# A change to a kernel

A Trainium2 kernel in raw Bass. Each change is traced through the code before it is run; then its result is given, and at the end why.

## The inputs

The reference program's inputs, by name, type and shape:

~~~text
x: float32 [6250, 256]
src: int32 [200000]
dst: int32 [200000]
L0_gnn_W_P_w: float32 [256, 128]
L0_gnn_W_P_b: float32 [128]
L0_gnn_W_pos: float32 [1, 128]
L0_gnn_q1: float32 [128, 128]
L0_gnn_k1: float32 [128, 128]
L0_gnn_v1: float32 [128, 128]
L0_gnn_ln1_s: float32 [128]
L0_gnn_ln1_b: float32 [128]
L0_gnn_q2: float32 [128, 128]
L0_gnn_k2: float32 [128, 128]
L0_gnn_v2: float32 [128, 128]
L0_gnn_ln2_s: float32 [128]
L0_gnn_ln2_b: float32 [128]
L0_gnn_inv_w: float32 [128, 256]
L0_gnn_inv_b: float32 [256]
L0_mix_w_norm1: float32 [256]
L0_mix_w_qkv: float32 [256, 768]
L0_mix_w_out: float32 [256, 256]
L0_mix_b_out: float32 [256]
L0_mix_w_norm2: float32 [256]
L0_ffn_W_gat: float32 [256, 16]
L0_ffn_att_src: float32 [4, 4]
L0_ffn_att_dst: float32 [4, 4]
L0_ffn_b_gat: float32 [16]
L0_ffn_ln_gamma: float32 [16]
L0_ffn_ln_beta: float32 [16]
L0_ffn_W1: float32 [4, 256, 512]
L0_ffn_b1: float32 [4, 512]
L0_ffn_W2: float32 [4, 512, 256]
L0_ffn_b2: float32 [4, 256]
L0_ffn_edge_index: int32 [2, 131072]
~~~

## The kernel

This version passes the check below. Parts that the changes do not touch are left out, as marked.

~~~python
from contextlib import ExitStack, contextmanager
import numpy as np
import concourse.bass as bass
from concourse import mybir
ALU = mybir.AluOpType
ACT = mybir.ActivationFunctionType
AX = mybir.AxisListType.X
AXY = mybir.AxisListType.XY
F32 = mybir.dt.float32
BF16 = mybir.dt.bfloat16
F16 = mybir.dt.float16
I32 = mybir.dt.int32
LANES = 128
PAIR = 2
NODE_TILE = 125
WIDTH = 20
BLOCK = 2 * WIDTH
BUCKETS = 50
# ... lines 19 to 22 left out
GROUP = 4
SLOTS = 4
# ... lines 25 to 66 left out
def sem_set(nc, ctx, prefix, names):
    handles = ctx.enter_context(semaphores(nc, [f"{prefix}_{n}" for n in names]))
    return dict(zip(names, handles))
NODES = 6250
BLANK_STEP = 15
def constants(nc, ctx):
    def sb(name, shape, dt=F32):
        return ctx.enter_context(nc.sbuf_tensor(name, shape, dt))
# ... lines 75 to 77 left out
    c.node_no = sb("node_no", [LANES, GROUP, NODE_TILE])
# ... lines 79 to 129 left out
    s.prev, s.same, s.before = (sb(n, [LANES, GROUPS]) for n in ("prev", "same", "before"))
# ... lines 131 to 172 left out
def sort_edges(nc, c, s, g):
    p, n, blocks = g.parts, g.groups, g.blocks
    rows = SPANS * LANES
    with ExitStack() as st:
        def sb(name, shape, dt=F32):
            return st.enter_context(nc.sbuf_tensor(f"{g.name}_{name}", shape, dt))
        def psum(name, banks):
            return st.enter_context(nc.psum_tensor(f"{g.name}_{name}", [LANES, 512 * banks], F32))
# ... lines 181 to 185 left out
        hot = sb("hot", [LANES, 2, 2, BUCKETS, WIDTH], F16)
# ... lines 187 to 209 left out
        ps_a, ps_b, ps_c = psum("ps_a", 2), psum("ps_b", 2), psum("ps_c", 1)
        ps_perm = [psum(f"ps_perm{h}", 1) for h in range(2)]
        m = sem_set(nc, st, g.name, SORT_SEMS)
# ... lines 213 to 217 left out
        def _(sp):
# ... lines 219 to 224 left out
            sp.dma_start(g.table.rearrange("(p q l) -> p q l", p=LANES, l=LANES),
                         s.zeros[:].unsqueeze(1).broadcast_to([LANES, g.chunks, LANES])).then_inc(m["cleared"], 16)
            words = BLANK_STEP * g.source.shape[1]
            pieces = 2 * BLANK_STEP
            sp.dma_start(g.source[NODES:NODES + BLANK_STEP * LANES].rearrange("(p k) d -> p (k d)", p=LANES)
                         .rearrange("p (q l) -> p q l", q=pieces),
                         s.zeros[:, 0:words // pieces].unsqueeze(1).broadcast_to([LANES, pieces, words // pieces]))\
# ... lines 232 to 236 left out
            for k in range(blocks):
                wait(sp, m["ranked"], 2 * (k - 1))
                sp.dma_start(hot[p:p + 2, k % 2].rearrange("d g b w -> d g (b w)"),
# ... lines 240 to 244 left out
        def one_hot(dve, k, done):
            wait(dve, m["counted"] if done == k else m["ranked"], k - 1 if done == k else 2 * (k - 1))
            dve.tensor_tensor(hot[0:p, k % 2], s.bucket_no[0:p].unsqueeze(1).broadcast_to([p, 2, BUCKETS, WIDTH]),
                              bucket[:, 2 * k:2 * k + 2].unsqueeze(2).broadcast_to([p, 2, BUCKETS, WIDTH]),
                              ALU.is_equal).then_inc(m["one_hots"], 1)
        @block.vector
        def _(dve):
# ... lines 252 to 264 left out
            for k in range(blocks):
                one_hot(dve, k, k)
# ... lines 267 to 302 left out
            chain(dve.tensor_tensor(base_i[:], counts[:], shift[:].unsqueeze(2).broadcast_to([n, BUCKETS, WIDTH]),
# ... lines 304 to 331 left out
            one_hot(dve, 0, -1)
            one_hot(dve, 1, -1)
            dve.wait_ge(m["dests"], 1)
            dests = ps_c[:, 0:blocks * SPANS * 2].rearrange("r (k a d) -> r d k a", a=SPANS, d=2)
            chain(dve.tensor_tensor(low_dest[:], dests[:, 1], s.row_start[:].unsqueeze(1)
                                    .broadcast_to([LANES, blocks, SPANS]), ALU.add))
# ... lines 338 to 343 left out
            for i in range(blocks + 2):
# ... lines 345 to 361 left out
                if 0 <= i - 1 < blocks:
                    wait(dve, m["permuted"], i - 2)
                    dve.wait_ge(m["low16"], i)
                    dve.tensor_tensor(hot_low[:, q], s.low_no[0:p],
                                      low[:, q].unsqueeze(1).broadcast_to([p, LANES, BLOCK]), ALU.is_equal)
                    dve.wait_ge(m["slot16"], i)
                    wait(dve, m["hot"], i - 1)
                    chain(dve.tensor_tensor(hot_slot[:], s.slot_no[0:p],
                                            slot[:, q].unsqueeze(1).broadcast_to([p, SLOTS_F, BLOCK]), ALU.is_equal))
# ... lines 371 to 376 left out
                if i + 2 < blocks:
                    one_hot(dve, i + 2, -1)
                if 0 <= i - 1 < blocks:
                    dve.tensor_tensor(moves[:, q], hot_slot[:].unsqueeze(1).broadcast_to([p, 2, SLOTS_F, BLOCK]),
                                      digits[:, :, i - 1].unsqueeze(2).broadcast_to([p, 2, SLOTS_F, BLOCK]), ALU.mult)\
                        .then_inc(m["hot"], 1)
        @block.scalar
        def _(act):
            for k in range(blocks):
                act.wait_ge(m["low"], k + 1)
                wait(act, m["hot"], k - 1)
                act.copy(low[:, k % 2], low_i[:, k % 2]).then_inc(m["low16"], 1)
                act.wait_ge(m["slot"], k + 1)
                act.copy(slot[:, k % 2], slot_i[:, k % 2]).then_inc(m["slot16"], 1)
        @block.tensor
        def _(pe):
            for k in range(blocks):
                pe.wait_ge(m["one_hots"], k + 1)
                for h in range(2):
                    at_col = GROUPS - 1 - (2 * k + h)
                    for a in range(2):
                        ins = pe.matmul(ps_a[0:n, a * 512:a * 512 + HALF * WIDTH], s.pick[0:p, at_col:at_col + n],
                                        hot[0:p, k % 2, h, a * HALF:(a + 1) * HALF, :], start=k + h == 0,
# ... lines 400 to 422 left out
            def permute(k):
                pe.wait_ge(m["hot"], k + 1)
# ... lines 425 to 429 left out
            for k in range(blocks):
                pe.wait_ge(m["one_hots"], blocks + k + 1)
                pe.wait_ge(base_in[k % 2], 16 * (k // 2 + 1))
                for h in range(2):
                    wait(pe, m["reduced"], 2 * (k - 1) + h + 1)
                    for a in range(2):
                        out = ps_rank[h][0:p, a * 512:a * 512 + HALF * WIDTH]
                        ins = pe.matmul(out, s.rank[0:p + 2, 0:p], hot[0:p + 2, k % 2, h, a * HALF:(a + 1) * HALF, :],
# ... lines 438 to 465 left out
def unpack(nc, st, c, g, also=None):
# ... lines 467 to 470 left out
    with ExitStack() as us:
# ... lines 472 to 474 left out
        ps = [us.enter_context(nc.psum_tensor(f"{g.name}_ps_un{h}", [LANES, 512], F32)) for h in range(2)]
        row_i = us.enter_context(nc.sbuf_tensor(f"{g.name}_row_i", [LANES, g.chunks, LANES], I32))
        row16 = us.enter_context(nc.sbuf_tensor(f"{g.name}_row16", [LANES, g.chunks, LANES], BF16))
        m = sem_set(nc, us, f"{g.name}_un", ["lists_in", "turned", "steps", "taken", "row_ready", "rows_out"])
# ... lines 479 to 522 left out
def wait(eng, sem, value):
    if not isinstance(value, int) or value > 0:
        eng.wait_ge(sem, value)
def pipeline(eng, total, slots, parts):
    lags = [lag for lag, _ in parts]
    def step(round_, offset):
        for lag, part in parts:
            n = offset + lag
            if isinstance(round_, int) and not 0 <= round_ * slots + n < total:
# ... lines 532 to 534 left out
    rounds = (total - max(lags)) // slots
# ... lines 536 to 540 left out
    for s in range(rounds * slots, total - min(lags)):
        step(0, s)
def edge_steps(eng, total, parts, beside=None, last=0):
    lags = [lag for lag, _ in parts]
    for n in range(-max(lags), max(total - min(lags), last)):
        for lag, part in parts:
            k = n + lag
            if 0 <= k < total:
                part(k, k // SLOTS, k % SLOTS)
        if beside is not None:
            beside(n)
def node_steps(eng, total, parts):
    pipeline(eng, total, 2, parts)
# ... lines 554 to 574 left out
def load_local(sp, g, local, sems, used, beside=None, last=0):
    def part(k, r, j):
        wait(sp, used, (k - SLOTS) + 1)
        sp.nop(nofuse=True)
        sp.dma_start(local[:, j], g.loc_rows[bass.ds(k * GROUP * LANES, GROUP * LANES)].partition_broadcast(LANES))\
            .then_inc(sems["local_in"][j], 16)
    edge_steps(sp, g.edge_tiles // GROUP, [(0, part)], beside, last)
def own_tile(g, k):
    return g.loc[:, bass.ds(k * GROUP, GROUP)].unsqueeze(2).broadcast_to([LANES, GROUP, NODE_TILE])
def gather_rows(pool, g, rows, source, gathered, used, also=None):
    for k in range(g.edge_tiles // GROUP):
# ... lines 586 to 589 left out
        for e in range(GROUP):
            t = k * GROUP + e
# ... lines 592 to 594 left out
HEADS, HEAD = 8, 16
D = HEADS * HEAD
SUMS = D + HEADS
def attend(nc, c, name, g, qs, kv, acc, beside):
    with ExitStack() as st:
        def sb(n, shape, dt=F32):
            return st.enter_context(nc.sbuf_tensor(f"{name}_{n}", shape, dt))
        def psum(n):
            return [st.enter_context(nc.psum_tensor(f"{name}_{n}{h}", [LANES, 512], F32)) for h in range(2)]
        kv_e = sb("kv_e", [LANES, SLOTS, GROUP, 2 * D])
        hot = sb("hot", [LANES, SLOTS, GROUP, NODE_TILE])
        hot_t = sb("hot_t", [NODE_TILE, 2, GROUP * LANES])
        local = sb("local", [LANES, SLOTS, GROUP * LANES], BF16)
        prod = sb("prod", [LANES, GROUP * D])
        dots_sb = sb("dots", [LANES, 2, GROUP * HEADS])
        clipped = sb("clipped", [LANES, 2, GROUP * HEADS])
# ... lines 611 to 622 stand in the diff
        def _(sp):
            sp.dma_start(tile_of[:], g.pair_tile.rearrange("(a n) -> a n", a=1)).then_inc(m["tiles_in"], 16)
            side.sync(sp)
            load_local(sp, g, local, m, m["near_hots"], lambda n: side.load(sp, n), side.last)
        @block.gpsimd
        def _(pool):
            gather_rows(pool, g, lambda j, e: kv_e[:, j, e, :], kv, m["gathered"], used=m["weighted"])
        @block.tensor
        def _(pe):
            pe.wait_ge(m["tiles_in"], 16)
            numbers = TileNumbers(nc, pe, tile_of, g)
            def fetch_q(k, r, j):
                pe.wait_ge(m["near_hots"], k + 1)
                wait(pe, m["prods"], k - 1)
                for p in range(per):
                    t = numbers.of(k * per + p)
                    for e in range(PAIR * p, PAIR * (p + 1)):
                        ins = pe.matmul(ps_q[j % 2][:, e * D:(e + 1) * D], hot_t[:, j % 2, e * LANES:(e + 1) * LANES],
                                        at(qs, t), start=True, stop=True)
                ins.then_inc(m["q_ready"], 1)
# ... lines 643 to 648 stand in the diff
                    for e in range(PAIR):
                        ins = pe.matmul(ps_sum[j % 2][0:NODE_TILE, p * 256:p * 256 + SUMS],
                                        hot[:, j, PAIR * p + e, :], vals[:, j % 2, PAIR * p + e, :],
                                        start=e == 0, stop=e == PAIR - 1)
                ins.then_inc(m["summed"], 1)
            edge_steps(pe, total, [(-2, add_up), (1, fetch_q)], lambda n: side.tensor(pe, n), side.last)
        @block.scalar
# ... lines 656 to 665 stand in the diff
            dve.wait_ge(m["tiles_in"], 16)
            numbers = TileNumbers(nc, dve, tile_of, g)
            def dots(k, r, j):
                dve.wait_ge(m["q_ready"], k + 1)
                dve.wait_ge(m["gathered"][j], (r + 1) * (16 * GROUP))
                wait(dve, m["dots"], k)
                dve.tensor_tensor(prod[:].rearrange("p (e d) -> p e d", e=GROUP),
# ... lines 673 to 680 stand in the diff
                dve.wait_ge(m["local_in"][j], (r + 1) * 16)
                wait(dve, m["q_ready"], k - 1)
                dve.tensor_scalar(hot_t[:, j % 2, :], local[0:NODE_TILE, j], c.lane_no[0:NODE_TILE, :], None, ALU.is_equal)\
                    .then_inc(m["near_hots"], 1)
            def sum_dots(k, r, j):
                dve.wait_ge(m["prods"], k + 1)
                wait(dve, m["clips"], k - 1)
                dve.tensor_reduce(dots_sb[:, j % 2, :], prod[:].rearrange("p (h d) -> p h d", d=HEAD),
# ... lines 689 to 697 stand in the diff
                wait(dve, m["exps"], k - 1)
                dve.tensor_scalar(clipped[:, j % 2, :], dots_sb[:, j % 2, :], -10.0, 10.0, ALU.max, ALU.min)\
                    .then_inc(m["clips"], 1)
            def add_sums(k, r, j):
                dve.wait_ge(m["summed"], k + 1)
                for p in range(per):
                    a = at(acc, numbers.of(k * per + p))
                    wait(dve, m["added"], 2 * k + p)
                    dve.tensor_tensor(a, a, ps_sum[j % 2][0:NODE_TILE, p * 256:p * 256 + SUMS], ALU.add)\
                        .then_inc(m["added"], 1)
                numbers.load((k + 1) * per)
            edge_steps(dve, total, [(0, dots), (2, near_hot), (0, sum_dots), (-1, weigh), (0, clip), (1, one_hot),
                                    (-2, add_sums)], lambda n: side.vector(dve, n), side.last)
GIN = 256
KC = GIN // LANES
TILE_ROWS = "(t p) d -> p t d"
TURNED = 4
def over(row, tiles):
    return row.unsqueeze(1).broadcast_to([row.shape[0], tiles, row.shape[1]])
def each(value, width):
    return value.unsqueeze(2).broadcast_to([value.shape[0], value.shape[1], width])
def load_row(q, tensor, row, sem):
    q.dma_start(tensor, row.partition_broadcast(tensor.shape[0])).then_inc(sem, 16)
MIX_PACE, MIX_BATCH, MIX_RING = 8, 5, 7
class Keys:
    def __init__(self, nc, c, ins, st, tiles, x_turned, ratio, key_values, key_sums):
        def sb(n, shape):
            return st.enter_context(nc.sbuf_tensor(f"keys_{n}", shape, F32))
        def psum(n):
            return st.enter_context(nc.psum_tensor(f"keys_{n}", [LANES, 512], F32))
# ... lines 728 to 733 left out
        self.ps_kv, self.ps_sum = psum("ps_kv"), [psum(f"ps_sum{ch}") for ch in range(KC)]
        self.m = sem_set(nc, st, "keys", ["w_in", "w_ready", "kv_ps", "k_copied", "v_copied", "k_min", "k_exped",
                                          "k_ready", "summed", "values"])
# ... lines 737 to 753 left out
    def vector(self, dve, n):
# ... lines 755 to 767 left out
        if t is not None:
            dve.wait_ge(m["k_exped"], t + 1)
            wait(dve, m["summed"], t)
            dve.scalar_tensor_tensor(out=self.k[:], in0=self.k_raw[:], scalar=0.0, in1=self.k_exp[:],
                                     op0=ALU.max, op1=ALU.add).then_inc(m["k_ready"], 1)
        if n == MIX_PACE * (self.tiles - 1) + 14:
            dve.wait_ge(m["summed"], self.tiles)
            for ch in range(KC):
                dve.tensor_tensor(self.key_values[:, ch, :], self.ps_sum[ch][:, 0:LANES], self.c.same_head[:], ALU.mult)
                dve.tensor_scalar(self.key_sums[:, ch, :], self.c.same_head[:], self.ps_sum[ch][:, LANES:LANES + 1],
                                  None, ALU.mult).then_inc(m["values"], 1)
            dve.wait_ge(m["values"], KC)
    def tensor(self, pe, n):
# ... lines 781 to 792 left out
        if t is not None:
            pe.wait_ge(m["k_ready"], t + 1)
            pe.wait_ge(m["v_copied"], t + 1)
            for ch in range(KC):
                sum_of = pe.matmul(self.ps_sum[ch][:, 0:LANES + 1], self.k[:, ch * LANES:(ch + 1) * LANES],
                                   self.v[:, ch, :], start=t == 0, stop=t == self.tiles - 1)
            sum_of.then_inc(m["summed"], 1)
    def scalar(self, act, n):
        m = self.m
        t = self.tile_at(n, 7)
        if t is not None:
# ... lines 804 to 807 left out
            wait(act, m["summed"], t)
# ... lines 809 to 812 left out
        if t is not None:
            act.wait_ge(m["k_min"], t + 1)
            act.activation(self.k_exp[:], self.k_exp[:], ACT.Exp).then_inc(m["k_exped"], 1)
class Mix:
    def __init__(self, nc, c, ins, st, X, mean, rstd, mean_rstd, mix_rstd, key_values, key_sums):
        def sb(n, shape, dt=F32):
            return st.enter_context(nc.sbuf_tensor(f"mix_{n}", shape, dt))
        def psum(n):
            return st.enter_context(nc.psum_tensor(f"mix_{n}", [LANES, 512], F32))
        self.c, self.ins, self.X, self.tiles, self.two = c, ins, X, X.shape[1], KC * NODE_TILE
        self.mean, self.rstd, self.mean_rstd, self.mix_rstd = mean, rstd, mean_rstd, mix_rstd
        self.key_values, self.key_sums = key_values, key_sums
        self.wq, self.wo = sb("wq", [LANES, KC, GIN]), sb("wo", [LANES, KC, GIN])
        self.w1 = sb("w1", [LANES, KC])
        self.b, self.w2 = sb("b", [1, GIN]), sb("w2", [NODE_TILE, GIN])
        self.xr = sb("xr", [NODE_TILE, GIN])
        self.xT = sb("xT", [LANES, KC, NODE_TILE])
        self.q_raw, self.q, self.den, self.o = (sb(n, [LANES, self.two]) for n in ("q_raw", "q", "den", "o"))
        self.H = sb("H", [NODE_TILE, MIX_RING, GIN])
# ... lines 832 to 838 stand in the diff
                                         "finished"])
        self.last = MIX_PACE * (self.tiles - 1) + 21 + MIX_BATCH
    def tile_at(self, n, offset):
        t, late = divmod(n - offset, MIX_PACE)
        return t if late == 0 and 0 <= t < self.tiles else None
    def batch_at(self, n, offset):
        t = self.tile_at(n, offset)
        return t // MIX_BATCH if t is not None and t % MIX_BATCH == MIX_BATCH - 1 else None
    def sync(self, sp):
        m, ins = self.m, self.ins
        sp.dma_start(self.wq[:], ins["L0_mix_w_qkv"][:, 0:GIN].rearrange("(c p) n -> p c n", p=LANES))\
            .then_inc(m["w_in"], 16)
# ... lines 851 to 858 left out
    def vector(self, dve, n):
        m, X, two = self.m, self.X, self.two
# ... lines 861 to 872 left out
        if t is not None:
            dve.wait_ge(m["q_copied"], t + 1)
# ... lines 875 to 877 left out
        if t is not None:
            dve.wait_ge(m["q_exped"], t + 1)
            dve.scalar_tensor_tensor(out=self.q[:], in0=self.q_raw[:], scalar=0.0, in1=self.q[:],
                                     op0=ALU.max, op1=ALU.add).then_inc(m["q_ready"], 1)
        t = self.tile_at(n, 11)
        if t is not None:
            dve.wait_ge(m["o_ps"], t + 1)
            wait(dve, m["o_ready"], t)
            dve.tensor_scalar(self.den[:], self.ps_o[:, two:2 * two], 1e-6, None, ALU.add).then_inc(m["den"], 1)
# ... lines 887 to 891 left out
        if t is not None:
            dve.wait_ge(m["inverse"], t + 1)
            wait(dve, m["h_ps"], t)
            dve.tensor_tensor(self.o[:], self.ps_o[:, 0:two], self.den[:], ALU.mult).then_inc(m["o_ready"], 1)
        t = self.tile_at(n, 15)
        if t is not None:
# ... lines 898 to 900 left out
            dve.tensor_tensor(h, h, self.ps_h[0:NODE_TILE, 0:GIN], ALU.add).then_inc(m["h_out"], 1)
# ... lines 902 to 925 left out
                dve.wait_ge(m["shifted"], t + 1)
                dve.tensor_tensor(X[:, t], X[:, t], self.scaled[:], ALU.add).then_inc(m["finished"], 1)
        for i in range(MIX_BATCH):
            b = self.batch_at(n, 20 + i)
            if b is not None:
                t = b * MIX_BATCH + i
                dve.wait_ge(m["roots"], b + 1)
                wait(dve, m["finished"], t)
                dve.scalar_tensor_tensor(out=self.scaled[:], in0=self.H[:, t % MIX_RING], scalar=at2(self.ms, t),
                                         in1=self.w2[:], op0=ALU.mult, op1=ALU.mult).then_inc(m["scaled"], 1)
    def tensor(self, pe, n):
        m, two = self.m, self.two
        t = self.tile_at(n, 3)
        if t is not None:
            pe.wait_ge(m["normed"], t + 1)
            wait(pe, m["turned_sb"], t)
            for ch in range(KC):
                turn = pe.transpose(self.ps_t[:, ch * NODE_TILE:(ch + 1) * NODE_TILE],
                                    self.xr[:, ch * LANES:(ch + 1) * LANES], self.c.ident[0:NODE_TILE, 0:NODE_TILE])
            turn.then_inc(m["turned"], 1)
        t = self.tile_at(n, 5)
        if t is not None:
            pe.wait_ge(m["w_ready"], 2)
            pe.wait_ge(m["turned_sb"], t + 1)
            wait(pe, m["q_copied"], t)
            for d in range(KC):
                for ch in range(KC):
                    q_of = pe.matmul(self.ps_q[:, d * NODE_TILE:(d + 1) * NODE_TILE],
                                     self.wq[:, ch, d * LANES:(d + 1) * LANES], self.xT[:, ch, :], start=ch == 0,
                                     stop=ch == KC - 1)
            q_of.then_inc(m["q_ps"], 1)
        t = self.tile_at(n, 10)
        if t is not None:
            pe.wait_ge(m["q_ready"], t + 1)
            wait(pe, m["o_ready"], t)
            for table, side in ((self.key_values, 0), (self.key_sums, two)):
                for ch in range(KC):
                    a = side + ch * NODE_TILE
                    out_of = pe.matmul(self.ps_o[:, a:a + NODE_TILE], table[:, ch, :],
# ... lines 965 to 967 left out
        if t is not None:
            pe.wait_ge(m["o_ready"], t + 1)
            wait(pe, m["h_out"], t)
            pe.matmul(self.ps_h[0:NODE_TILE, 0:GIN], self.c.ones[0:1, 0:NODE_TILE], self.b[:], start=True, stop=False)
            for ch in range(KC):
                h_of = pe.matmul(self.ps_h[0:NODE_TILE, 0:GIN], self.o[:, ch * NODE_TILE:(ch + 1) * NODE_TILE],
                                 self.wo[:, ch, :], start=False, stop=ch == KC - 1)
            h_of.then_inc(m["h_ps"], 1)
    def scalar(self, act, n):
        m = self.m
        t = self.tile_at(n, 4)
        if t is not None:
            act.wait_ge(m["turned"], t + 1)
            wait(act, m["q_ps"], t)
            act.copy(self.xT[:], self.ps_t[:, 0:self.two].rearrange("p (c n) -> p c n", c=KC))\
                .then_inc(m["turned_sb"], 1)
        t = self.tile_at(n, 6)
        if t is not None:
            act.wait_ge(m["q_ps"], t + 1)
            wait(act, m["q_ready"], t)
            act.copy(self.q_raw[:], self.ps_q[:, 0:self.two]).then_inc(m["q_copied"], 1)
        t = self.tile_at(n, 8)
        if t is not None:
            act.wait_ge(m["q_min"], t + 1)
            act.activation(self.q[:], self.q[:], ACT.Exp).then_inc(m["q_exped"], 1)
# ... lines 993 to 1006 left out
FH, EXPERTS = 4, 4
FE = FH * EXPERTS
# ... lines 1009 to 1021 left out
def enter(nc, c, ins, x_in, X, E, qs, kv, acc, mean, rstd, mean_rstd, mix_rstd, ratio, x_turned):
# ... lines 1023 to 1025 left out
    with ExitStack() as st:
        def sb(n, shape, dt=F32):
            return st.enter_context(nc.sbuf_tensor(f"enter_{n}", shape, dt))
        def psum(n):
            return [st.enter_context(nc.psum_tensor(f"enter_{n}{h}", [LANES, 512], F32)) for h in range(2)]
# ... lines 1031 to 1040 left out
        ps_e = psum("ps_e")
        ps_t, ps_p = (st.enter_context(nc.psum_tensor(f"enter_{n}", [LANES, 512], F32)) for n in ("ps_t", "ps_p"))
        m = sem_set(nc, st, "enter", ["w_in", "w_ready", "cleared", "chain", "var_ready", "std_ready", "ms_ready",
                                      "root_ready", "scales", "normed", "turned", "turned_sb", "projected", "e_out",
                                      "et_out", "qkv", "q_copied", "kv_copied"])
# ... lines 1046 to 1048 left out
        turned_ps = ps_t[:, 0:KC * NODE_TILE]
# ... lines 1050 to 1169 left out
        def _(act):
# ... lines 1171 to 1180 left out
            def copy_turned(t, h):
# ... lines 1182 to 1184 left out
                act.copy(xT[:, t % TURNED], turned_ps.rearrange("p (c n) -> p c n", c=KC)).then_inc(m["turned_sb"], 1)
            def copy_kv(t, h):
                act.wait_ge(m["qkv"], t + 1)
                act.copy(qs[:, t], ps_p[0:NODE_TILE, 0:D]).then_inc(m["q_copied"], 1)
                wait(act, stored[h], t // 2 * 32)
                act.nop(nofuse=True)
                act.copy(kv_sb[:, h, :], ps_p[0:NODE_TILE, D:3 * D]).then_inc(m["kv_copied"], 1)
# ... lines 1192 to 1206 left out
            act.wait_ge(m["q_copied"], tiles)
class Norm:
    def __init__(self, nc, c, name, st, acc, E, scale, shift):
# ... lines 1210 to 1215 left out
        self.m = sem_set(nc, st, name, ["w_in", "var_ready", "root_ready", "normed"])
# ... lines 1217 to 1219 left out
    def vector(self, dve, chain, i):
        m, a = self.m, slice(i * CHUNK, (i + 1) * CHUNK)
        E, mean, var = self.E[:, a], self.mean[:, a], self.var[:, a]
        sums, weights = self.acc[:, a, 0:D], self.acc[:, a, D:SUMS]
        heads = sums.rearrange("p t (h d) -> p t h d", d=HEAD)
        chain(dve.tensor_scalar(weights, weights, 1e-8, None, ALU.add))
        chain(dve.reciprocal(weights, weights))
        chain(dve.tensor_tensor(heads, heads, weights.unsqueeze(3).broadcast_to([NODE_TILE, CHUNK, HEADS, HEAD]),
# ... lines 1228 to 1236 left out
        chain(dve.tensor_tensor(E, E, over(self.s[:], CHUNK), ALU.mult))
# ... lines 1238 to 1240 left out
        dve.tensor_tensor(E, E, over(self.b[:], CHUNK), ALU.add).then_inc(m["normed"], 1)
# ... lines 1242 to 1246 left out
def between(nc, c, ins, acc, E, qs, kv):
    tiles = E.shape[1]
    chunks = tiles // CHUNK
    with ExitStack() as st:
        def sb(n, shape, dt=F32):
            return st.enter_context(nc.sbuf_tensor(f"between_{n}", shape, dt))
        def psum(n):
            return [st.enter_context(nc.psum_tensor(f"between_{n}{h}", [LANES, 512], F32)) for h in range(2)]
# ... lines 1255 to 1258 left out
        ps_t, ps_p = psum("ps_t"), psum("ps_p")
        m = sem_set(nc, st, "between", ["w_in", "chain", "cleared", "turned", "turned_sb", "qkv", "q_copied",
# ... lines 1261 to 1287 left out
        def _(pe):
            pe.wait_ge(m["w_in"], 48)
            def turn(t, h):
                pe.wait_ge(normal.m["normed"], t // CHUNK + 1)
                wait(pe, m["turned_sb"], t - 1)
                pe.transpose(ps_t[h][:, 0:NODE_TILE], E[:, t, :], c.ident[0:NODE_TILE, 0:NODE_TILE])\
# ... lines 1294 to 1305 left out
        def _(act):
            def copy_turned(t, h):
                act.wait_ge(m["turned"], t + 1)
                wait(act, m["qkv"], t - 1)
                act.copy(ET[:, h, :], ps_t[h][:, 0:NODE_TILE]).then_inc(m["turned_sb"], 1)
            def copy_qkv(t, h):
                act.wait_ge(m["qkv"], t + 1)
                act.copy(qs[:, t], ps_p[h][0:NODE_TILE, 0:D]).then_inc(m["q_copied"], 1)
                wait(act, stored[h], t // 2 * 32)
                act.nop(nofuse=True)
                act.copy(kv_sb[:, h, :], ps_p[h][0:NODE_TILE, D:3 * D]).then_inc(m["kv_copied"], 1)
# ... lines 1317 to 1324 left out
            act.wait_ge(m["q_copied"], tiles)
def leave(nc, c, ins, acc, E, X, mean, rstd, row, a_dst, best, table, x_rows, x_turned, layer, rows_stored):
    tiles = E.shape[1]
    chunks = tiles // CHUNK
    with ExitStack() as st:
        def sb(n, shape, dt=F32):
            return st.enter_context(nc.sbuf_tensor(f"leave_{n}", shape, dt))
        def psum(n):
            return [st.enter_context(nc.psum_tensor(f"leave_{n}{h}", [LANES, 512], F32)) for h in range(2)]
# ... lines 1334 to 1344 left out
        ps_t, ps_x, ps_u, ps_h = psum("ps_t"), psum("ps_x"), psum("ps_u"), psum("ps_h")
        m = sem_set(nc, st, "leave", ["w_in", "chain", "turned", "turned_sb", "x_ps", "added", "var_ready",
# ... lines 1347 to 1372 left out
        def _(pe):
# ... lines 1374 to 1379 left out
            def times_inv(t, h):
                pe.wait_ge(m["turned_sb"], t + 1)
                wait(pe, m["added"], t - 1)
# ... lines 1383 to 1410 left out
        def _(act):
            def copy_turned(t, h):
                act.wait_ge(m["turned"], t + 1)
                wait(act, m["x_ps"], t - 1)
                act.copy(ET[:, h, :], ps_t[h][:, 0:NODE_TILE]).then_inc(m["turned_sb"], 1)
# ... lines 1416 to 1426 left out
            def h_out(t, h):
                act.wait_ge(m["h_ps"], t + 1)
                act.copy(row[:, t, 0:FE], ps_h[h][0:NODE_TILE, 0:FE]).then_inc(m["h_out"], 1)
# ... lines 1430 to 1447 left out
        def _(dve):
            chain = Chain(dve, m["chain"])
            normal.vector(dve, chain, 0)
            for i in range(chunks):
                a = slice(i * CHUNK, (i + 1) * CHUNK)
                for t in range(i * CHUNK, (i + 1) * CHUNK + 1):
                    if t < (i + 1) * CHUNK:
                        dve.wait_ge(m["x_ps"], t + 1)
                        dve.tensor_tensor(X[:, t], X[:, t], ps_x[t % 2][0:NODE_TILE, 0:GIN], ALU.add)\
                            .then_inc(m["added"], 1)
                    if t > i * CHUNK:
                        dve.wait_ge(m["added"], t)
# ... lines 1460 to 1483 left out
def neighbour_max(nc, c, g, table, best, src_sb, layer, rows_stored):
    with ExitStack() as st:
        def sb(n, shape, dt=F32):
            return st.enter_context(nc.sbuf_tensor(f"max_{n}", shape, dt))
        def psum(n, count, dt=F32):
            return [st.enter_context(nc.psum_tensor(f"max_{n}{h}", [LANES, 2048 // (4 if dt == F32 else 2)], dt))
                    for h in range(count)]
# ... lines 1491 to 1499 left out
        m = sem_set(nc, st, "max", ["tiles_in", "far_ready", "a_turned", "a_sb", "kept",
# ... lines 1501 to 1506 left out
        total = g.edge_tiles // GROUP
# ... lines 1508 to 1510 left out
        def _(sp):
            sp.dma_start(tile_of[:], g.pair_tile.rearrange("(a n) -> a n", a=1)).then_inc(m["tiles_in"], 16)
# ... lines 1513 to 1521 left out
        def _(pe):
            def turn_a(k, r, j):
                pe.wait_ge(m["gathered"][j], (r + 1) * (16 * GROUP))
# ... lines 1525 to 1537 left out
        def _(act):
            def copy_a(k, r, j):
                act.wait_ge(m["a_turned"], k + 1)
                wait(act, m["spread3"], k - 1)
                act.copy(a_t[:, j % 2, :], ps_a[j % 2][0:SPLIT * FH, 0:GROUP * LANES]).then_inc(m["a_sb"], 1)
            def keep(k, r, j):
                act.wait_ge(m["gathered"][j], (r + 1) * (16 * GROUP))
                act.nop(nofuse=True)
                act.copy(src_sb[:, bass.ds(k * GROUP, GROUP), :], rows[:, j, :, 0:FE + FH]).then_inc(m["kept"], 1)
            edge_steps(act, total, [(1, copy_a), (0, keep)], lambda n: layer.scalar(act, n), layer.last)
        @block.vector
        def _(dve):
            dve.wait_ge(m["tiles_in"], 16)
# ... lines 1551 to 1577 left out
def router_weights(nc, c, row, a_dst, best, node_info, gacc):
    tiles = row.shape[1]
    with ExitStack() as st:
# ... lines 1581 to 1585 left out
        m = sem_set(nc, st, "self", ["chain", "own_ready", "exp_ready"])
        block = st.enter_context(nc.Block())
        @block.vector
        def _(dve):
# ... lines 1590 to 1599 left out
            for h in range(FH):
                last = dve.tensor_tensor(gacc[:, :, h * EXPERTS:(h + 1) * EXPERTS],
# ... lines 1602 to 1605 left out
        def _(act):
            act.wait_ge(m["own_ready"], 1)
            act.activation(gacc[:, :, FE:FE + FH], own[:], ACT.Exp).then_inc(m["exp_ready"], 1)
WIDE = 8
SPLIT_SUMS = SPLIT * (FE + FH)
def neighbour_sum(nc, c, g, src_sb, node_info, gacc, ans):
    pairs = WIDE // PAIR
    with ExitStack() as st:
        def sb(n, shape, dt=F32):
            return st.enter_context(nc.sbuf_tensor(f"gs_{n}", shape, dt))
        def psum(n):
            return [st.enter_context(nc.psum_tensor(f"gs_{n}{h}", [LANES, 512], F32)) for h in range(2)]
        node_no = sb("node_no", [LANES, WIDE, NODE_TILE], BF16)
        hot = sb("hot", [LANES, 4, WIDE, NODE_TILE], BF16)
# ... lines 1620 to 1623 left out
        vals = sb("vals", [LANES, 4, WIDE, FE + FH])
# ... lines 1625 to 1628 left out
        ps_n, ps_sum = psum("ps_n"), psum("ps_sum")
        m = sem_set(nc, st, "gs", ["tiles_in", "cleared", "one_hots", "near_hots", "fetched", "info", "sums", "leaky",
# ... lines 1631 to 1633 left out
        total = g.edge_tiles // WIDE
# ... lines 1635 to 1638 left out
        def _(sp):
            sp.dma_start(tile_of[:], g.pair_tile.rearrange("(a n) -> a n", a=1)).then_inc(m["tiles_in"], 16)
            def load(k, r, j):
                wait(sp, m["near_hots"], (k - 4) + 1)
# ... lines 1643 to 1651 left out
        def _(pool):
            def weigh(k, r, j):
                pool.wait_ge(m["exps"], k + 1)
                pool.tensor_tensor(vals[:, k % 4, :, 0:FE].rearrange("p e (h x) -> p e h x", h=FH),
                                  src_of(k)[:, :, 0:FE].rearrange("p e (h x) -> p e h x", h=FH),
                                  vals[:, k % 4, :, FE:FE + FH].unsqueeze(3)
                                  .broadcast_to([LANES, WIDE, FH, EXPERTS]), ALU.mult).then_inc(m["weighted"], 1)
# ... lines 1659 to 1666 left out
            def sums(k, r, j):
                pool.wait_ge(m["info"], k + 1)
                wait(pool, m["exps"], (k - 4) + 1)
# ... lines 1670 to 1677 left out
        def _(pe):
            pe.wait_ge(m["tiles_in"], 16)
# ... lines 1680 to 1682 left out
            def fetch(k, r, j):
                pe.wait_ge(m["near_hots"], k + 1)
# ... lines 1685 to 1692 left out
            def add_up(k, r, j):
                pe.wait_ge(m["split"], k + 1)
                pe.wait_ge(m["one_hots"], k + 1)
                wait(pe, m["added"], pairs * (k - 2) + pairs)
# ... lines 1697 to 1702 left out
                ins.then_inc(m["summed"], 1)
            steps(pe, [(1, load_tiles), (-5, add_up), (1, fetch)])
        @block.scalar
        def _(act):
            def exps(k, r, j):
                act.wait_ge(m["less"], k + 1)
                wait(act, m["split"], (k - 4) + 1)
                act.activation(vals[:, k % 4, :, FE:FE + FH], e_sb[:, k % 4], ACT.Exp).then_inc(m["exps"], 1)
            def high(k, r, j):
                act.wait_ge(m["weighted"], k + 1)
                wait(act, m["summed"], (k - 4) + 1)
                act.copy(parts[:, k % 4, :, 0, :], vals[:, k % 4]).then_inc(m["high"], 1)
            def middle(k, r, j):
                act.wait_ge(m["rest"], k + 1)
                act.copy(parts[:, k % 4, :, 1, :], rest[:, k % 4]).then_inc(m["middle"], 1)
            steps(act, [(-3, high), (-4, middle), (-1, exps)])
        @block.vector
        def _(dve):
# ... lines 1721 to 1723 left out
            dve.wait_ge(m["tiles_in"], 16)
# ... lines 1725 to 1729 left out
            def one_hot(k, r, j):
                wait(dve, m["summed"], (k - 4) + 1)
                dve.tensor_tensor(hot[:, k % 4], node_no[:], g.loc[:, bass.ds(k * WIDE, WIDE)].unsqueeze(2)
                                  .broadcast_to([LANES, WIDE, NODE_TILE]), ALU.is_equal).then_inc(m["one_hots"], 1)
            def near_hot(k, r, j):
                dve.wait_ge(m["local_in"][j], (r + 1) * 16)
                wait(dve, m["fetched"], k - 1)
                dve.tensor_scalar(hot_t[:, j % 2, :], local[0:NODE_TILE, j], c.lane_no[0:NODE_TILE, :], None, ALU.is_equal)\
                    .then_inc(m["near_hots"], 1)
# ... lines 1739 to 1745 left out
            def add_sum(p):
                def add(k, r, j):
                    t = numbers.of(k * pairs + p)
                    dve.wait_ge(m["summed"], k + 1)
                    wait(dve, m["added"], pairs * k + p)
                    dve.tensor_tensor(at(acc3, t), at(acc3, t), ps_sum[j % 2][0:NODE_TILE, p * SPLIT_SUMS:
                                                                              (p + 1) * SPLIT_SUMS], ALU.add)\
                        .then_inc(m["added"], 1)
# ... lines 1754 to 1756 left out
            dve.wait_ge(m["added"], pairs * total)
            for n in range(SPLIT):
                chain(dve.tensor_tensor(gacc[:], gacc[:], acc3[:, :, n * (FE + FH):(n + 1) * (FE + FH)], ALU.add))
def gates(nc, c, ins, gacc, gate, ans):
    tiles = gacc.shape[1]
    with ExitStack() as st:
# ... lines 1763 to 1771 left out
        m = sem_set(nc, st, "gate", ["w_in", "chain", "var_ready", "root_ready", "exp_in", "exp_ready"])
# ... lines 1773 to 1780 left out
        def _(act):
# ... lines 1782 to 1787 left out
            act.activation(score[:], score[:], ACT.Exp).then_inc(m["exp_ready"], 1)
        @block.vector
        def _(dve):
# ... lines 1791 to 1794 left out
            for h in range(FH):
                last = dve.tensor_tensor(agg[:, :, h * EXPERTS:(h + 1) * EXPERTS],
# ... lines 1797 to 1835 left out
class Experts:
    def __init__(self, nc, c, ins, tiles, x_turned, outs, st):
# ... lines 1838 to 1846 left out
        self.m = sem_set(nc, st, "ex", ["w_in", "hidden", "gelus", "summed", "added"])
# ... lines 1848 to 1857 left out
    def buffers(self, st):
# ... lines 1859 to 1863 left out
        self.ps_h, self.ps_o = (st.enter_context(self.nc.psum_tensor(f"ex_{n}", [LANES, 512], F32))
# ... lines 1865 to 1874 left out
    def sync(self, sp, n):
# ... lines 1876 to 1882 left out
        if late == 0 and 0 <= s < self.steps:
            sp.wait_ge(self.m["added"], PARTS * (s + 1))
# ... lines 1885 to 1889 left out
    def tensor(self, pe, n):
# ... lines 1891 to 1896 left out
        if 0 <= v < self.units:
            e, k = v % PARTS // 2, v % 2
            pe.wait_ge(m["gelus"], v // 2 * 2 + 2)
            wait(pe, m["added"], v)
# ... lines 1901 to 1903 left out
            ins.then_inc(m["summed"], 1)
# ... lines 1905 to 1916 left out
    def scalar(self, act, n):
# ... lines 1918 to 1924 left out
        wait(act, m["summed"], u // 2 * 2 - 2)
# ... lines 1926 to 1929 left out
    def vector(self, dve, n):
# ... lines 1931 to 1939 left out
        dve.wait_ge(m["summed"], v + 1)
        dve.tensor_tensor(self.y[:, s % 2, k, e, :], self.ps_o[0:NODE_TILE, 0:GIN], self.b2[:, e, :], ALU.add)\
            .then_inc(m["added"], 1)
# ... lines 1943 to 1958 left out
def answer(nc, ans, gate, out):
    with ExitStack() as st:
        stored = st.enter_context(semaphores(nc, [f"ans_stored{j}" for j in range(HELD)]))
        m = sem_set(nc, st, "ans", ["added"])
        block = st.enter_context(nc.Block())
        pairs = ans.pairs
        def store(q, p):
            q.wait_ge(m["added"], PARTS * (p + 1))
# ... lines 1967 to 1983 left out
        def _(dve):
            for p in range(pairs):
                dve.wait_ge(ans.loaded[p % HELD], 64 * (p // HELD + 1))
                for e in range(EXPERTS):
                    for n in range(2):
                        x = ans.slot(p)[:, n, EXPERTS * GIN:ALL]
                        if e:
                            dve.wait_ge(m["added"], PARTS * p + 2 * e + n - 1)
                        dve.scalar_tensor_tensor(out=x, in0=ans.slot(p)[:, n, e * GIN:(e + 1) * GIN],
                                                 scalar=at(gate, 2 * p + n)[:, e:e + 1], in1=x, op0=ALU.mult,
                                                 op1=ALU.add).then_inc(m["added"], 1)
def program(nc, ins, out):
    with ExitStack() as ctx:
# ... lines 1997 to 2017 left out
        weights, x_stack = ExitStack(), ExitStack()
        X = sb(x_stack, "X", [NODE_TILE, tiles, GIN])
        with ExitStack() as gs:
# ... lines 2021 to 2036 left out
            row, a_dst, best = (routed.enter_context(nc.sbuf_tensor(n, [NODE_TILE, tiles, width], F32, side="right"))
# ... lines 2038 to 2069 left out
~~~

## The check

Each version is built for the chip and then run in the instruction-level simulator with its race detector on. The run must end, and the outputs must be finite and agree with the reference within bounds. A version can fail by a data race, a semaphore race, a deadlock, NaN or inf, wrong values, a read of memory that it has not written, or a refusal by the build. The simulator fills memory that was never written with NaN and refuses most reads of bytes that still belong to an earlier tile. The race detector takes semaphore waits and drains, with what follows from them, as order. Queue order serves between TensorE's matmuls and transposes, except in the row-tile case below; on another engine it does not order a compute instruction's write after an earlier compute instruction's read, whatever the distance. It also counts as data races, when nothing orders them, two engines on one PSUM bank and 32-partition quadrant, reads included; two matmuls from different row tiles of one tiling mode into one bank and quadrant; and two Pool instructions in which different Q7 cores both read or both write the same 16 partitions, the cores being counted from each operand's start partition. A wait on an engine's compute instruction covers its earlier compute instructions. Most reads of SBUF or PSUM bytes last written under another tensor's name are refused, padding included.

## Change 1, to the kernel above

~~~diff
--- before.py
+++ after.py
@@ -611,12 +611,16 @@
         vals = sb("vals", [LANES, 2, GROUP, SUMS])
         tile_of = sb("tile_of", [1, g.pairs], I32)
         ps_q, ps_sum = psum("ps_q"), psum("ps_sum")
-        m = sem_set(nc, st, name, ["tiles_in", "one_hots", "near_hots", "q_ready", "prods",
-                                   "dots", "clips", "exps", "weighted", "summed", "added"])
+        ps_node = st.enter_context(nc.psum_tensor(f"{name}_ps_node", [LANES, 512], F32))
+        node_no = ps_node[:, 0:GROUP * NODE_TILE].rearrange("p (e n) -> p e n", e=GROUP)
+        m = sem_set(nc, st, name, ["tiles_in", "node_nos", "one_hots", "near_hots", "q_ready", "prods",
+                                   "dots", "clips", "exps", "exps_out", "weighted", "summed", "added"])
         m["gathered"] = c.gathered[name]
         m["local_in"] = st.enter_context(semaphores(nc, [f"{name}_local_in{j}" for j in range(SLOTS)]))
         total = g.edge_tiles // GROUP
         side = beside(st)
+        def weights(j):
+            return ps_sum[j][:, SUMS:SUMS + GROUP * HEADS]
         block = st.enter_context(nc.Block())
         per = GROUP // PAIR
         @block.sync
@@ -643,6 +647,7 @@
                 numbers.load((k + 1) * per)
             def add_up(k, r, j):
                 pe.wait_ge(m["weighted"], k + 1)
+                pe.wait_ge(m["exps_out"], k + 1)
                 pe.wait_ge(m["one_hots"], k + 1)
                 wait(pe, m["added"], 2 * (k - 2) + 2)
                 for p in range(GROUP // PAIR):
@@ -656,10 +661,11 @@
         def _(act):
             def exps(k, r, j):
                 act.wait_ge(m["clips"], k + 1)
+                act.activation(weights(j % 2), clipped[:, j % 2, :], ACT.Exp).then_inc(m["exps"], 1)
+                act.wait_ge(m["exps"], k + 1)
                 wait(act, m["summed"], k - 1)
-                act.activation(vals[:, j % 2, :, D:SUMS],
-                               clipped[:, j % 2, :].rearrange("p (e h) -> p e h", e=GROUP), ACT.Exp)\
-                    .then_inc(m["exps"], 1)
+                act.copy(vals[:, j % 2, :, D:SUMS], weights(j % 2).rearrange("p (e h) -> p e h", e=GROUP))\
+                    .then_inc(m["exps_out"], 1)
             edge_steps(act, total, [(0, exps)], lambda n: side.scalar(act, n), side.last)
         @block.vector
         def _(dve):
@@ -673,8 +679,11 @@
                                   ps_q[j % 2][:, :].rearrange("p (e d) -> p e d", e=GROUP),
                                   kv_e[:, j, :, 0:D], ALU.mult).then_inc(m["prods"], 1)
             def one_hot(k, r, j):
+                if k == 0:
+                    dve.tensor_copy(node_no, c.node_no[:]).then_inc(m["node_nos"], 1)
+                    dve.wait_ge(m["node_nos"], 1)
                 wait(dve, m["summed"], (k - SLOTS) + 1)
-                dve.tensor_tensor(hot[:, j], c.node_no[:],
+                dve.tensor_tensor(hot[:, j], node_no,
                                   own_tile(g, k), ALU.is_equal)\
                     .then_inc(m["one_hots"], 1)
             def near_hot(k, r, j):
@@ -689,9 +698,11 @@
                                   AX, ALU.add).then_inc(m["dots"], 1)
             def weigh(k, r, j):
                 dve.wait_ge(m["exps"], k + 1)
+                wait(dve, m["summed"], k - 1)
                 dve.tensor_tensor(vals[:, j % 2, :, 0:D].rearrange("p e (h d) -> p e h d", d=HEAD),
                                   kv_e[:, j, :, D:2 * D].rearrange("p e (h d) -> p e h d", d=HEAD),
-                                  vals[:, j % 2, :, D:SUMS].unsqueeze(3).broadcast_to([LANES, GROUP, HEADS, HEAD]),
+                                  weights(j % 2).rearrange("p (e h) -> p e h", e=GROUP).unsqueeze(3)
+                                  .broadcast_to([LANES, GROUP, HEADS, HEAD]),
                                   ALU.mult).then_inc(m["weighted"], 1)
             def clip(k, r, j):
                 dve.wait_ge(m["dots"], k + 1)
@@ -832,7 +843,8 @@
         self.square, self.scaled = self.xr, sb("scaled", [NODE_TILE, GIN])
         self.shift = sb("shift", [NODE_TILE, GIN])
         self.ms = sb("ms", [NODE_TILE, self.tiles])
-        self.ps_t, self.ps_q, self.ps_o, self.ps_h = (psum(n) for n in ("ps_t", "ps_q", "ps_o", "ps_h"))
+        turned_q, self.ps_o, self.ps_h = (psum(n) for n in ("ps_t_q", "ps_o", "ps_h"))
+        self.ps_t, self.ps_q = turned_q[:, 0:self.two], turned_q[:, self.two:2 * self.two]
         self.m = sem_set(nc, st, "mix", ["w_in", "w_ready", "normed", "turned", "turned_sb", "q_ps", "q_copied",
                                          "q_min", "q_exped", "q_ready", "o_ps", "den", "inverse", "o_ready", "h_ps",
                                          "h_base", "h_out", "squared", "stepped", "shifted", "ms", "root", "roots", "scaled",
~~~

### Trace

1. The diff, hunk by hunk.
 - Attend setup: adds `ps_node` (one bank), the view `node_no` of its columns 0..499, semaphores `node_nos` and `exps_out`, and `weights(j)`, which is columns 136..167 of `ps_sum[j]` (SUMS = 136, GROUP*HEADS = 32).
 - `add_up` on PE: an added wait for `exps_out` >= k+1.
 - `exps` on ACT: Exp now goes to `weights(j % 2)`, then a self-wait on `exps`, then a copy into `vals[..., D:SUMS]` that increments `exps_out`.
 - `one_hot` on DVE: a one-time copy of `c.node_no` into PSUM, then `node_no` as the first input.
 - `weigh` on DVE: an added wait on `summed` >= k-1, and a factor read from `weights(j % 2)`.
 - `Mix`: `ps_t` and `ps_q` become columns 0..249 and 250..499 of one bank.

2. Does PSUM still fit? Attend now holds ps_q 2 + ps_sum 2 + ps_node 1 = 5 banks. Mix holds 3, down from 4, for a total of 8. Keys holds `ps_kv` and two `ps_sum`, also 3, for a total of 8. The Trainium skill gives 8 banks per partition, and the passing Mix version already used 8. `psum_tensor(..., [LANES, 512], F32)` is one 2 KiB bank each, so the sum closes.

3. Are the new operands legal? The PSUM writes are fp32: `weights` from ACT and `node_no` from DVE. In `weigh`, one input is `kv_e` in SBUF and the other is PSUM. In `one_hot`, `node_no` is PSUM and `own_tile(g, k)` comes from `g.loc`, which is also read by other code as a lane-indexed table; only one PSUM tensor is added. The skill allows at most one PSUM tensor input to a VectorE instruction. PE reads `vals` and `hot` from SBUF still. GpSimd touches neither `weights` nor `node_no`. No refusal is visible.

4. Are the columns disjoint and written before they are read? The sums use columns 0..135 and 256..391; `weights` uses 136..167. Exp writes all 32 columns on 128 partitions before either reader passes `exps` >= k+1. `start` clears bits in the bank and not data, so `weights` survives a matmul. `node_no` has 4*125 = 500 columns, all written by `tensor_copy(node_no, c.node_no[:])` before the `node_nos` >= 1 wait. Values are right in this respect.

5. Can the new waits close a cycle? For k = 2, ACT copy(2) needs `summed` >= 1, which is add_up(0). That needs `weighted` >= 1, `exps_out` >= 1 and `one_hots` >= 1. The first comes from weigh(0) at DVE step 1, the second from copy(0), which has no `summed` wait, and the third from one_hot(0) at step -1. On DVE, weigh(2) at step 3 also needs add_up(0), at PE step 2, which lies before fetch_q(3). For a middle k, copy(k) and weigh(k) need add_up(k-2), whose inputs are all of index k-2, plus `added` for add_sums(k-4). The last trip, total-1, has the same shape, since add_up(total-3) precedes it on PE. No cycle.

6. Do the two readers of `weights` share a bank at once? After Exp, ACT runs:
 `act.wait_ge(m["exps"], k + 1)`, `wait(act, m["summed"], k - 1)`, `act.copy(vals[...], weights(j % 2)...)`.
 DVE runs `dve.wait_ge(m["exps"], k + 1)`, `wait(dve, m["summed"], k - 1)`, `dve.tensor_tensor(..., weights(j % 2)...)`.
 For k = 0, both `summed` waits vanish because `wait` skips value -1. Once `exps` is 1, ACT copy(0) and DVE weigh(0) may both read bank `ps_sum[0]` on all 128 partitions. `weigh` does not wait for `exps_out`, and the copy does not wait for `weighted`; `exps_out` is waited for on PE only among the printed lines. The DVE instructions just before weigh(0), at step 1, are dots(1), near_hot(3) and sum_dots(1). Their waits are `q_ready`, `gathered`, `dots`, `local_in` and `prods`, none of which names copy(0).

7. Could an indirect chain order that pair? add_up(0) waits for both `weighted` and `exps_out`, so it follows both and orders neither against the other. fetch_q(1), which dots(1) needs, is at PE step 0, before add_up(0). The side code of Mix or Keys runs at the end of each step: ACT's side part for step 0 follows copy(0), and DVE's for step 0 precedes weigh(0). A side wait at DVE step 0 on an ACT side instruction of step 0 could cover copy(0) at one particular trip, and some of the side lines are left out. Yet the side work is paced by `MIX_PACE = 8`, so it cannot be relied on at every step, and each later k repeats the pair. For k = 1, the same two waits on `exps` >= 2 are the only links. The skill states that ScalarE-read with VectorE-read on one bank and quadrant collides, so this is a bank conflict, not a harmless pair of reads.

8. Does the Exp write itself meet other users of its bank? Take k = 4, bank 0. Exp(4) waits only for `clips` >= 5. At DVE step 4 the order is dots(4), near_hot(6), sum_dots(4), weigh(3), clip(4), one_hot(5), add_sums(2). So clip(4) precedes add_sums(2), which reads bank 0 on DVE. weigh(3) waits for `summed` >= 2, add_up(1) only; fetch_q(4) follows add_up(1) on PE but precedes add_up(2). ACT's own copy(3) waited for `summed` >= 2 as well. Thus add_up(2), a PE write to bank 0, and add_sums(2) are both unordered against Exp(4). Side parts finished before these instructions belong to step 3 or earlier, and add_up(2) sits at PE step 4 ahead of that step's side part, so they cannot supply the edge. This is a second conflict, and the side code cannot hide it.

9. Is Exp(4) safe against old readers of `weights(0)`? weigh(2), at DVE step 3, precedes clip(4), so `clips` covers it. copy(2) on ACT precedes Exp(3), and the wait for `exps` >= 4 before copy(3) covers it. This part closes; only the bank's other users in step 8 remain.

10. Is the merged Mix bank ordered? transpose(t) at offset 3 waits for `turned_sb` >= t, so the old `ps_t` read is done. The old `ps_q` read, `q_copied` t, precedes `q_ready` t, which PE awaited at offset 10 of tile t-1 (step 8t+2, before 8t+3). The q matmuls wait for `turned_sb` >= t+1, so ACT's read of `ps_t` is complete. The ACT q copy waits for `q_ps` >= t+1, behind which PE has no new writes to this bank until the next transpose. The groups run one after another, so shared clearing of written bits harms nothing. This closes.

11. Weighing: space, legality, initialisation and deadlock all close. The ACT copy and DVE `weigh` reading one `ps_sum` bank after the same `exps` value are met earliest, at k = 0. The Exp write against add_up(k-2) and add_sums(k-2) follows from k = 2 on, and no printed wait or side wait can order it. The forecast is a data race in the form of a PSUM bank conflict.

Verdict before the run: it fails with a data race (chance of passing: 3 in 100).

### Result

The version failed with a data race.

~~~text
PsumBankConflict: PSUM bank conflict (core 0): DVE READ(att1_ps_sum0) and the earlier Activation READ(att1_ps_sum0) both use PSUM bank 2, partitions 0-31, and nothing orders them: the earlier instruction is Activation instruction #304 and engine DVE is only synchronized with Activation instructions through #303.
Prior Instruction I-29430 : ACT TensorCopy wait:S[att1_exps]>=1 out=[dt.float32@att1_vals_set+128:[[1088, 128], [136, 4], [1, 8]]] in=[dt.float32@att1_ps_sum0_set+136:[[512, 128], [1, 32]]]  update:S[att1_exps_out]++1
Current Instruction I-31906 : DVE TensorTensor wait:S[att1_exps]>=1 out=[dt.float32@att1_vals_set:[[1088, 128], [136, 4], [1, 128]]] in=[dt.float32@att1_kv_e_set+128:[[4096, 128], [256, 4], [1, 128]], dt.float32@att1_ps_sum0_set+136:[[512, 128], [1, 32], [0, 16]]] op=AluOpType.mult  update:S[att1_weighted]++1
~~~

## Trying a fix

Step 6 found it: Activation #304 is copy(0), the DVE TensorTensor is weigh(0), both reading `att1_ps_sum0` in bank 2 after `att1_exps` >= 1. `weigh` must wait for `exps_out`. Step 8's conflict also needs a cure: Exp must wait on `added` for `add_sums` of k-2.

~~~diff
--- before.py
+++ after.py
@@ -662,4 +662,5 @@
             def exps(k, r, j):
                 act.wait_ge(m["clips"], k + 1)
+                wait(act, m["added"], 2 * (k - 2) + 2)
                 act.activation(weights(j % 2), clipped[:, j % 2, :], ACT.Exp).then_inc(m["exps"], 1)
                 act.wait_ge(m["exps"], k + 1)
@@ -698,5 +699,5 @@
                                   AX, ALU.add).then_inc(m["dots"], 1)
             def weigh(k, r, j):
-                dve.wait_ge(m["exps"], k + 1)
+                dve.wait_ge(m["exps_out"], k + 1)
                 wait(dve, m["summed"], k - 1)
                 dve.tensor_tensor(vals[:, j % 2, :, 0:D].rearrange("p e (h d) -> p e h d", d=HEAD),
~~~

Copy(k) now completes before weigh(k), and Exp(k) follows add_sums(k-2), hence add_up(k-2). The new risk is a cycle: Exp(k) needs add_sums(k-2) at DVE step k, while weigh(k) stands at step k+1, and add_up(k-2) needs only work of index k-2, so none closes. `added` and `exps_out` rise in an ordered chain. The side code, partly left out, and the merged Mix bank remain the smaller doubts. Chance of passing: 90 in 100.

The patched version passed the check.

The run confirms that the patched version builds and passes; it was not run on a chip. The patch cures the pair in the message. The `added` hunk was not tested alone. Given up are the overlap of copy(k) with weigh(k) and an Exp ahead of `add_sums` of k-2. Exp could instead write straight to `vals` again and `weigh` take its factor from there, losing part of the change. "needs only work of index k-2" is false: add_up(k-2) also waits on `added` for add_sums(k-4).

## Why change 1 failed

The check's rule, "two engines on one PSUM bank and 32-partition quadrant, reads included", decides both faults. Before the change Exp wrote its result straight to `vals` in SBUF, so ACT never touched `ps_sum` in the printed attend lines.

A chip would be harmed if the two reads overlap: the Trainium skill's PSUM page measured ScalarE-read with VectorE-read on one bank and quadrant as `PSUM_COLLISION`, mostly with wrong data. This kernel on a chip is not run.

The trace in hindsight. The forecast was right. Steps 6 and 7 decided it, and they hold. The result settles step 7's doubt about left-out side code: it gave no order for this pair. That the patched version, with the same banks and operands, built and passed also bears out steps 2 and 3, whose bank sum and reading of `g.loc` leaned partly on lines left out.

Step 8's second fault recounts correctly, but no run shows it, and its claim that side code cannot hide it rests on left-out lines. The patched version orders it with Exp's wait on `added`.

To carry over. When a change puts an intermediate in PSUM and two engines read it after the same increment, look for a wait between the two readers: on trn2, ScalarE and VectorE reads of one bank and quadrant collide too.
